# Reordering the sync queue's per-slot work (input load, two DMA transposes, output store) and the waits that gate it in the steady loop

A Trainium2 kernel in raw Bass, reviewed for correctness before it was run.

## The reference

~~~python
import numpy as np
import jax
import jax.numpy as jnp
def _softmax(x, axis=-1):
    return jax.nn.softmax(x, axis=axis)
def _gelu(x):
    return jax.nn.gelu(x, approximate=True)
def _silu(x):
    return jax.nn.silu(x)
def _sigmoid(x):
    return jax.nn.sigmoid(x)
def _layernorm(x, axis=-1, eps=1e-5):
    m = jnp.mean(x, axis=axis, keepdims=True)
    v = jnp.var(x, axis=axis, keepdims=True)
    return (x - m) / jnp.sqrt(v + eps)
def _scatter_add(tgt, idx, src, axis=0):
    return tgt.at[idx].add(src)
def _segment_sum(src, seg, n):
    return jax.ops.segment_sum(src, seg, n)
kernel_name = 'mk_adj_preln_d2_adj_512_28f7ba'
def setup_inputs(seed: int = 0):
    np.random.seed(seed)
    _w = jnp.asarray
    def _rec_inputs():
        import jax
        import jax.numpy as jnp
        _gk = jax.random.key(seed)
        x = -0.001547 + 1.001 * jax.random.normal(jax.random.fold_in(_gk, 1), (128, 128, 512), jnp.float32)
        _w = (1.0 + jnp.arange(128, dtype=jnp.float32)) ** -0.5
        _w = _w / _w.mean()
        _pij = jnp.clip(0.125 * _w[:, None] * _w[None, :], 0.0, 1.0)
        _a = jax.random.uniform(jax.random.fold_in(_gk, 2), (128, 128)) < _pij
        _a = jnp.logical_or(_a, jnp.swapaxes(_a, -1, -2))
        _a = jnp.logical_or(_a, jnp.eye(128, dtype=bool))
        _af = _a.astype(jnp.float32)
        _af = _af * jax.random.uniform(jax.random.fold_in(_gk, 3), (128, 128), jnp.float32, 0.05, 0.237401)
        adj = _af
        return x, adj
    x, adj = _rec_inputs()
    def _L0_gnn_setup():
        import jax, jax.numpy as jnp
        import numpy as np
        key = jax.random.key(seed)
        k1, k2, k3, k4 = jax.random.split(key, 4)
        B, D, N = (4, 128, 512)
        scale = 1.0 / np.sqrt(2 * D)
        x = jax.random.normal(k1, (B, D, N), dtype=jnp.float32)
        W1 = jax.random.normal(k2, (D, D), dtype=jnp.float32) * scale
        W2 = jax.random.normal(k3, (D, D), dtype=jnp.float32) * scale
        b = jax.random.normal(k4, (D,), dtype=jnp.float32) * scale
        return {'x': x, 'W1': W1, 'W2': W2, 'b': b}
    _L0_gnn_all = _L0_gnn_setup()
    _L0_gnn_in = {k: v for k, v in _L0_gnn_all.items() if k in ('b', )}
    del _L0_gnn_all
    def _L1_gnn_setup():
        import jax, jax.numpy as jnp
        import numpy as np
        B, N, D = (4, 2048, 512)
        H, HD = (8, 64)
        key = jax.random.key(seed)
        ks = jax.random.split(key, 6)
        x = jax.random.normal(ks[0], (B, N, D), dtype=jnp.float32)
        adj = (jax.random.uniform(ks[1], (N, N)) < 0.1).astype(jnp.float32)
        adj = jnp.maximum(adj, jnp.eye(N, dtype=jnp.float32))
        s = 0.02
        Wq = jax.random.normal(ks[2], (D, H * HD), dtype=jnp.float32) * s
        Wk = jax.random.normal(ks[3], (D, H * HD), dtype=jnp.float32) * s
        Wv = jax.random.normal(ks[4], (D, H * HD), dtype=jnp.float32) * s
        bq = jnp.zeros((H * HD,), dtype=jnp.float32)
        bk = jnp.zeros((H * HD,), dtype=jnp.float32)
        bv = jnp.zeros((H * HD,), dtype=jnp.float32)
        return {'x': x, 'adj': adj, 'Wq': Wq, 'bq': bq, 'Wk': Wk, 'bk': bk, 'Wv': Wv, 'bv': bv}
    _L1_gnn_all = _L1_gnn_setup()
    _L1_gnn_in = {k: v for k, v in _L1_gnn_all.items() if k in ('Wq', 'bq', 'Wk', 'bk', 'Wv', 'bv', )}
    del _L1_gnn_all
    return {
        "x": x,
        "adj": adj,
        "L0_gnn_b": _L0_gnn_in["b"],
        "L1_gnn_Wq": _L1_gnn_in["Wq"],
        "L1_gnn_bq": _L1_gnn_in["bq"],
        "L1_gnn_Wk": _L1_gnn_in["Wk"],
        "L1_gnn_bk": _L1_gnn_in["bk"],
        "L1_gnn_Wv": _L1_gnn_in["Wv"],
        "L1_gnn_bv": _L1_gnn_in["bv"],
    }
def reference(x, adj, L0_gnn_b, L1_gnn_Wq, L1_gnn_bq, L1_gnn_Wk, L1_gnn_bk, L1_gnn_Wv, L1_gnn_bv):
    import jax
    import jax.numpy as jnp
    def _L0_gnn_ref(x, W1, W2, b):
        import jax, jax.numpy as jnp
        import numpy as np
        A = jnp.einsum('od,bdn->bon', W1, x)
        C = jnp.einsum('od,bdn->bon', W2, x) + b[None, :, None]
        pre = A[:, :, None, :] + (C - A)[:, :, :, None]
        out = jnp.max(jax.nn.relu(pre), axis=-1)
        return out
    def _L1_gnn_ref(x, adj, Wq, bq, Wk, bk, Wv, bv):
        import jax, jax.numpy as jnp
        import numpy as np
        B, N, D = (4, 2048, 512)
        H, HD = (8, 64)
        b, n, _ = x.shape
        q = (x @ Wq + bq).reshape(b, n, H, HD)
        k = (x @ Wk + bk).reshape(b, n, H, HD)
        v = (x @ Wv + bv).reshape(b, n, H, HD)
        scores = jnp.einsum('bihd,bjhd->bhij', q, k) / jnp.sqrt(jnp.float32(HD))
        mask = jnp.where(adj == 0, jnp.float32(-1000000000.0), jnp.float32(0.0))
        scores = scores + mask[None, None, :, :]
        weights = jax.nn.softmax(scores, axis=-1)
        out = jnp.einsum('bhij,bjhd->bihd', weights, v)
        return out.reshape(b, n, H * HD)
    h = jnp.maximum(_layernorm(x, axis=-1), 0.0)
    x = x + _L0_gnn_ref(h, adj, adj, L0_gnn_b)
    h = jnp.maximum(_layernorm(x, axis=-1), 0.0)
    x = x + _L1_gnn_ref(h, adj, L1_gnn_Wq, L1_gnn_bq, L1_gnn_Wk, L1_gnn_bk, L1_gnn_Wv, L1_gnn_bv)
    return x
_drawn_inputs = setup_inputs
def setup_inputs(seed=0):
    import zlib
    import numpy as np
    out = dict(_drawn_inputs(seed))
    spreads = {'L1_gnn_bq': (0.0, 0.8), 'L1_gnn_bk': (0.0, 0.8), 'L1_gnn_bv': (0.0, 0.302)}
    factors = {'L0_gnn_b': 3.242, 'L1_gnn_Wq': 8.0, 'L1_gnn_Wk': 8.0}
    for name, (base, spread) in spreads.items():
        noise = np.random.default_rng([zlib.crc32(name.encode()), seed]).standard_normal(out[name].shape)
        drawn = base * np.exp(spread * noise) if base else spread * noise
        out[name] = jnp.asarray(drawn.astype(out[name].dtype))
    for name, factor in factors.items():
        out[name] = (out[name] * factor).astype(out[name].dtype)
    return out
~~~

## The kernel before

This version passed the check below.

~~~python
from contextlib import ExitStack
import numpy as np
import concourse.bass as bass
from concourse import mybir
ALU = mybir.AluOpType
ACT = mybir.ActivationFunctionType
F32 = mybir.dt.float32
F16 = mybir.dt.float16
U32 = mybir.dt.uint32
AX = mybir.AxisListType
P = 128
H, HD = 8, 64
GROUP = 4
RING = 8
H_SCALE = 2.0 ** 11
W_SCALE = 2.0 ** 14
P_SCALE = 2.0 ** -21
BIAS_SHARE = 2.0 ** -8
EXP_BITS = 0x7F800000
LOAD_AHEAD, MOMENTS_AHEAD, NORM_AHEAD, TURN_AHEAD, PREP_AHEAD, X1_AHEAD = 8, 6, 5, 5, 4, 1
ATTN_BEHIND, OUT_BEHIND = 5, 6
def graph_layers(nc, x, adj, b0, wq, bq, wk, bk, wv, bv, out):
    B, N, D = x.shape
    assert N == P and D == H * HD and B % (2 * GROUP) == 0
    KC = D // P
    VW = HD + 1
    VP = HD + 2
    with ExitStack() as ctx:
        def sb(name, shape, dt=F32):
            return ctx.enter_context(nc.sbuf_tensor(name, shape, dt))
        def ps(name, shape, dt=F32):
            return ctx.enter_context(nc.psum_tensor(name, shape, dt))
        def sem(name):
            return ctx.enter_context(nc.semaphore(name))
        ident = sb("ident", [P, P])
        ones = sb("ones", [P, P])
        adj_sb = sb("adj_sb", [P, P])
        mask8 = sb("mask8", [P, P])
        adjT = sb("adjT", [P, 2, P], F16)
        w_raw = sb("w_raw", [P, 3, KC, D])
        w16 = sb("w16", [P, 3, 2, KC, D], F16)
        bqk = sb("bqk", [P, 2, KC])
        b0_col = sb("b0_col", [P, 1])
        bv_rows = sb("bv_rows", [P, D])
        peak = sb("peak", [P, 4])
        peak_all = sb("peak_all", [P, 4])
        peak_min = sb("peak_min", [P, 4])
        pow2 = sb("pow2", [P, 4])
        pow2_inv = sb("pow2_inv", [P, 4])
        pow2_inv15 = sb("pow2_inv15", [P, 4])
        pow2_invx = sb("pow2_invx", [P, 4])
        up = sb("up", [P, 4])
        down = sb("down", [P, 4])
        undo = sb("undo", [P, 3])
        redo = sb("redo", [P, 2])
        score_scale = sb("score_scale", [P, 1])
        bqk_peak = sb("bqk_peak", [P, 2])
        w_peak = sb("w_peak", [P, 2])
        bqk_up = sb("bqk_up", [P, 2, KC])
        minus_half = sb("minus_half", [P, 1])
        eps = sb("eps", [P, 1])
        plus_minus = sb("plus_minus", [P, 2])
        x_in = sb("x_in", [P, RING, D])
        xbv = sb("xbv", [P, D])
        x1 = sb("x1", [P, RING, D])
        y = sb("y", [P, 2, D])
        stats = sb("stats", [P, 2, 6])
        mean_var = sb("mean_var", [P, 2, 2])
        var_eps = sb("var_eps", [P, 2, 1])
        inv_std = sb("inv_std", [P, 2, 1])
        h_mul = sb("h_mul", [P, 2, 2])
        h_add = sb("h_add", [P, 2, 1])
        h32 = sb("h32", [P, 2, D])
        h16 = sb("h16", [P, 4, 2, D], F16)
        hT = sb("hT", [P, 2, 2, KC, GROUP, P], F16)
        a_max = sb("a_max", [P, RING, 1])
        c_col = sb("c_col", [P, RING, 1])
        qk32 = sb("qk32", [P, 2, GROUP * P])
        qkT = sb("qkT", [P, 2, 2, 2, KC, GROUP, P], F16)
        v16 = sb("v16", [P, 2, 2, GROUP, H, VP], F16)
        masked = sb("masked", [P, H, P])
        row_max = sb("row_max", [P, H])
        shifted = sb("shifted", [P, H, P])
        probs = sb("probs", [P, H, P])
        probs16 = sb("probs16", [P, 2, H, P], F16)
        probsT = sb("probsT", [P, 2, H, P], F16)
        inv_sum = sb("inv_sum", [P, 2, H // 2])
        out_scale = sb("out_scale", [P, 2, H // 2])
        attn = sb("attn", [P, 2, D])
        proj = ps("proj", [P, 4, 512])
        A_BANK, V_BANK = 2, 3
        sc = ps("sc", [P, 2, 512])
        o_ps = ps("o_ps", [P, 2, 512])
        o_view = o_ps[:, :, 0:H // 2 * VW].rearrange("p t (h e) -> p t h e", e=VW)
        x_loaded = [sem(f"x_loaded{i}") for i in range(RING)]
        y_stored = [sem(f"y_stored{i}") for i in range(2)]
        adj_loaded, bias_loaded = sem("adj_loaded"), sem("bias_loaded")
        w_loaded = [sem(f"w_loaded{j}") for j in range(3)]
        ident_step, pool_const = sem("ident_step"), sem("pool_const")
        peak_done, peak_all_done, scale_step, scale_done = sem("peak_done"), sem("peak_all_done"), sem("scale_step"), sem("scale_done")
        w_peak_done, down_done, undo_done, redo_done, bias_done, score_scale_done = (
            sem("w_peak_done"), sem("down_done"), sem("undo_done"), sem("redo_done"), sem("bias_done"), sem("score_scale_done"))
        mask_done, adjT_ready, heads_done, rests_done = sem("mask_done"), sem("adjT_ready"), sem("heads_done"), sem("rests_done")
        bn_done, mv_done, norm_step, norm_done = sem("bn_done"), sem("mv_done"), sem("norm_step"), sem("norm_done")
        h32_done, h_head_done, h_rest_done = sem("h32_done"), sem("h_head_done"), sem("h_rest_done")
        hT_done = [sem(f"hT_done{i}") for i in range(GROUP)]
        a_ready, a_evac = sem("a_ready"), sem("a_evac")
        qk_ready, qk_evac, qk_head_done, qk_rest_done = sem("qk_ready"), sem("qk_evac"), sem("qk_head_done"), sem("qk_rest_done")
        v_ready, v_head_done, v_evac = sem("v_ready"), sem("v_head_done"), sem("v_evac")
        s_ready, masked_done, max_done, shifted_done, probs_done = (
            sem("s_ready"), sem("masked_done"), sem("max_done"), sem("shifted_done"), sem("probs_done"))
        probs_head_done, probs_rest_done, probsT_done = sem("probs_head_done"), sem("probs_rest_done"), sem("probsT_done")
        o_ready, inv_sum_done, out_scale_done, o_evac = sem("o_ready"), sem("inv_sum_done"), sem("out_scale_done"), sem("o_evac")
        c_done, xc_done, x1_done, y_done = sem("c_done"), sem("xc_done"), sem("x1_done"), sem("y_done")
        def wait(eng, s, count):
            if not isinstance(count, int) or count > 0:
                eng.wait_ge(s, count)
        def in_range(base, k):
            return not isinstance(base, int) or 0 <= base + k < B
        def qk_place(k, u, part):
            return qkT[:, k // GROUP % 2, part, u // KC, u % KC, :, :].rearrange("p g n -> p (g n)")
        MATRICES = (3, 0, 2, 1)
        TAIL = [(B, k) for k in range(-ATTN_BEHIND, 0)]
        pairs_of_banks = (sc, proj[:, 0:2, :])
        def wait_transposed(eng, base, k):
            eng.wait_ge(hT_done[k % GROUP], 4 * (base + k - k % GROUP) + 16)
        def slots(eng, slot, after_first=None):
            for k in range(RING):
                slot(0, k)
                if k == 0 and after_first:
                    after_first()
            with eng.Fori(RING, B - 2 * RING + 1, RING) as base:
                for k in range(RING):
                    slot(base, k)
            for k in range(RING):
                slot(B - RING, k)
        block = ctx.enter_context(nc.Block())
        @block.sync
        def _(sp):
            def load(base, k):
                if in_range(base, k):
                    wait(sp, x1_done, base + k - RING + 1)
                    sp.dma_start(x_in[:, k % RING, :], x[base + k, :, :]).then_inc(x_loaded[k % RING], 16)
            def store(base, k):
                if in_range(base, k):
                    sp.wait_ge(y_done, base + k + 1)
                    sp.dma_start(out[base + k, :, :], y[:, k % 2, :]).then_inc(y_stored[k % 2], 16)
            load(0, 0)
            sp.dma_start(adj_sb[:, :], adj).then_inc(adj_loaded, 16)
            for k in range(1, PREP_AHEAD):
                load(0, k)
            for j, w in ((0, wq), (2, wv), (1, wk)):
                sp.dma_start(w_raw[:, j, :, :], w.rearrange("(c p) n -> p c n", p=P)).then_inc(w_loaded[j], 16)
            for k in range(PREP_AHEAD, LOAD_AHEAD):
                load(0, k)
            def transpose(base, k):
                if in_range(base, k):
                    sp.dma_start_transpose(
                        hT[:, k // GROUP % 2, :, :, k % GROUP, :].rearrange("p s c n -> p (s c) n"),
                        h16[:, k % 4, :, :].rearrange("p s n -> p (s n)")).then_inc(hT_done[k % GROUP], 16)
            def transpose_probs(base, k):
                if in_range(base, k):
                    sp.dma_start_transpose(probsT[:, :, :, :].rearrange("p s h n -> p (s h) n"),
                                           probs16[:, :, :, :].rearrange("p s h n -> p (s h n)")).then_inc(probsT_done, 16)
            def slot(base, k):
                store(base, k - OUT_BEHIND)
                if isinstance(base, int):
                    if in_range(base, k + TURN_AHEAD):
                        m = base + k + TURN_AHEAD
                        sp.wait_ge(h_rest_done, m + 1)
                        wait(sp, qk_ready, 2 * (m - m % GROUP - GROUP))
                        wait(sp, v_ready, m + 1 - 2 * GROUP)
                transpose(base, k + TURN_AHEAD)
                if isinstance(base, int) and in_range(base, k - ATTN_BEHIND):
                    sp.wait_ge(probs_rest_done, base + k - ATTN_BEHIND + 1)
                    wait(sp, o_ready, base + k - ATTN_BEHIND)
                transpose_probs(base, k - ATTN_BEHIND)
                load(base, k + LOAD_AHEAD)
            for k in range(TURN_AHEAD):
                sp.wait_ge(h_rest_done, k + 1)
                transpose(0, k)
            slots(sp, slot)
            for k in range(-ATTN_BEHIND, 0):
                sp.wait_ge(probs_rest_done, B + k + 1)
                sp.wait_ge(o_ready, B + k)
                transpose_probs(B, k)
                store(B, k - 1)
            store(B, -1)
            for k in range(2):
                sp.wait_ge(y_stored[k], 16 * (B // 2))
        @block.gpsimd
        def _(pool):
            pool.memset(ident[:, :], 0.0).then_inc(ident_step, 1)
            pool.memset(minus_half[:, :], -0.5).then_inc(pool_const, 1)
            pool.memset(eps[:, :], 1e-5).then_inc(pool_const, 1)
            pool.memset(plus_minus[:, 0:1], H_SCALE).then_inc(pool_const, 1)
            pool.memset(plus_minus[:, 1:2], -H_SCALE).then_inc(pool_const, 1)
            pool.wait_ge(ident_step, 1)
            pool.affine_select(out=ident[:, :], in_=ident[:, :], compare_op=ALU.not_equal, fill=1.0, base=0,
                               pattern=[[-1, P]], channel_multiplier=1).then_inc(ident_step, 1)
            pool.wait_ge(pool_const, 4)
            def norm_scales(base, k):
                if in_range(base, k):
                    r = k % 2
                    m = base + k
                    pool.wait_ge(mv_done, m + 1)
                    pool.tensor_tensor(var_eps[:, r, :], mean_var[:, r, 1:2], eps[:, :], ALU.add).then_inc(norm_step, 1)
                    pool.wait_ge(norm_step, 3 * m + 1)
                    pool.tensor_tensor(inv_std[:, r, :], var_eps[:, r, :], minus_half[:, :],
                                       ALU.pow).then_inc(norm_step, 1)
                    pool.wait_ge(norm_step, 3 * m + 2)
                    wait(pool, h_head_done, m - 1)
                    wait(pool, h32_done, m - 1)
                    pool.tensor_tensor(h_mul[:, r, :], inv_std[:, r, :].to_broadcast([P, 2]), plus_minus[:, :],
                                       ALU.mult).then_inc(norm_step, 1)
                    pool.wait_ge(norm_step, 3 * m + 3)
                    pool.tensor_tensor(h_add[:, r, :], mean_var[:, r, 0:1], h_mul[:, r, 1:2],
                                       ALU.mult).then_inc(norm_done, 1)
            def rest(base, k):
                if in_range(base, k):
                    pool.wait_ge(h32_done, base + k + 1)
                    pool.wait_ge(h_head_done, base + k + 1)
                    if in_range(base, k - 4):
                        pool.wait_ge(a_ready, base + k - 3)
                        wait_transposed(pool, base, k - 4)
                    pool.tensor_tensor(h16[:, k % 4, 1, :], h32[:, k % 2, :], h16[:, k % 4, 0, :],
                                       ALU.subtract).then_inc(h_rest_done, 1)
            def finish(base, k):
                if in_range(base, k):
                    m = base + k
                    pool.wait_ge(o_evac, m + 1)
                    pool.wait_ge(x1_done, m + 1)
                    wait(pool, y_stored[k % 2], (m - k % 2) * 8)
                    pool.tensor_tensor(y[:, k % 2, :], attn[:, k % 2, :], x1[:, k % RING, :],
                                       ALU.add).then_inc(y_done, 1)
            def add_c(base, k):
                if in_range(base, k):
                    m = base + k
                    wait(pool, y_done, m - RING + 1)
                    wait(pool, x1_done, m)
                    pool.tensor_tensor(xbv[:, :], x_in[:, k % RING, :], bv_rows[:, :], ALU.add).then_inc(xc_done, 1)
                    pool.wait_ge(xc_done, m + 1)
                    pool.wait_ge(c_done, m + 1)
                    pool.tensor_tensor(x1[:, k % RING, :], xbv[:, :],
                                       c_col[:, k % RING, :].to_broadcast([P, D]), ALU.add).then_inc(x1_done, 1)
            def qk_rest(base, k, u):
                if in_range(base, k):
                    count = 2 * (base + k) + u % 2 + 1
                    pool.wait_ge(qk_evac, count)
                    pool.wait_ge(qk_head_done, count)
                    pool.tensor_tensor(qk_place(k, u, 1), qk32[:, u % 2, :], qk_place(k, u, 0),
                                       ALU.subtract).then_inc(qk_rest_done, 1)
            def peak_over_rows(i):
                c = MATRICES[i]
                pool.wait_ge(peak_done, i + 1)
                pool.partition_all_reduce(peak_all[:, c:c + 1], peak[:, c:c + 1], P,
                                          bass.bass_isa.ReduceOp.max).then_inc(peak_all_done, 1)
            norm_scales(0, 0)
            peak_over_rows(0)
            norm_scales(0, 1)
            rest(0, 0)
            norm_scales(0, 2)
            rest(0, 1)
            norm_scales(0, 3)
            rest(0, 2)
            peak_over_rows(1)
            rest(0, 3)
            peak_over_rows(2)
            norm_scales(0, 4)
            rest(0, 4)
            norm_scales(0, 5)
            peak_over_rows(3)
            pool.wait_ge(bias_loaded, 64)
            for k in range(X1_AHEAD):
                add_c(0, k)
            assert (NORM_AHEAD, MOMENTS_AHEAD) == (5, 6)
            def slot(base, k):
                u = 2 * (k % GROUP)
                add_c(base, k + X1_AHEAD)
                rest(base, k + NORM_AHEAD)
                qk_rest(base, k, u)
                norm_scales(base, k + MOMENTS_AHEAD)
                qk_rest(base, k, u + 1)
                finish(base, k - OUT_BEHIND)
            slots(pool, slot)
            for k in range(-OUT_BEHIND, 0):
                finish(B, k)
        @block.scalar
        def _(act):
            def normalise(base, k):
                if in_range(base, k):
                    m = base + k
                    act.wait_ge(norm_done, m + 1)
                    wait(act, h_rest_done, m - 1)
                    if in_range(base, k - 4):
                        act.wait_ge(a_ready, m - 3)
                        wait_transposed(act, base, k - 4)
                    args = dict(scale=h_mul[:, k % 2, 0:1], bias=h_add[:, k % 2, :])
                    nc.scalar.activation(h32[:, k % 2, :], x_in[:, k % RING, :], ACT.Relu, **args).then_inc(h32_done, 1)
                    nc.scalar.activation(h16[:, k % 4, 0, :], x_in[:, k % RING, :], ACT.Relu, **args).then_inc(h_head_done, 1)
            def qk_out(base, k, u):
                if in_range(base, k):
                    count = 2 * (base + k) + u % 2 + 1
                    if isinstance(base, int) and base == 0 and k % GROUP % 2 == 0 and k < GROUP:
                        act.wait_ge(bias_done, u // KC + 1)
                    act.wait_ge(qk_ready, count)
                    place = proj[:, u % 2, :]
                    bias = bqk_up[:, u // KC, u % KC:u % KC + 1]
                    nc.scalar.activation(qk_place(k, u, 0), place, ACT.Identity, scale=P_SCALE, bias=bias).then_inc(qk_head_done, 1)
                    wait(act, qk_rest_done, count - 2)
                    nc.scalar.activation(qk32[:, u % 2, :], place, ACT.Identity, scale=P_SCALE, bias=bias).then_inc(qk_evac, 1)
            def v_head(base, k):
                if in_range(base, k):
                    act.wait_ge(v_ready, base + k + 1)
                    nc.scalar.activation(v16[:, 0, k // GROUP % 2, k % GROUP, :, 0:HD],
                                         proj[:, V_BANK, :].rearrange("p (h d) -> p h d", d=HD),
                                         ACT.Copy, scale=P_SCALE).then_inc(v_head_done, 1)
            def exps(base, k):
                if in_range(base, k):
                    m = base + k
                    act.wait_ge(shifted_done, m + 1)
                    wait(act, probsT_done, m * 16)
                    nc.scalar.activation(probs16[:, 0, :, :], shifted[:, :, :], ACT.Exp, scale=HD ** -0.5).then_inc(probs_head_done, 1)
                    wait(act, probs_rest_done, m)
                    nc.scalar.activation(probs[:, :, :], shifted[:, :, :], ACT.Exp, scale=HD ** -0.5).then_inc(probs_done, 1)
            def c_of(base, k):
                if in_range(base, k):
                    m = base + k
                    if isinstance(base, int) and m == 0:
                        act.wait_ge(down_done, 1)
                    act.wait_ge(a_evac, m + 1)
                    wait(act, x1_done, m - RING + 1)
                    nc.scalar.activation(c_col[:, k % RING, :], a_max[:, k % RING, :], ACT.Relu, scale=down[:, 3:4],
                                         bias=b0_col[:, :]).then_inc(c_done, 1)
            def w_head(j, batch):
                act.wait_ge(scale_done, batch + 1)
                nc.scalar.activation(w16[:, j, 0, :, :], w_raw[:, j, :, :], ACT.Identity, scale=up[:, j:j + 1]).then_inc(heads_done, 1)
            act.dma_start(b0_col[:, :], b0.rearrange("(p a) -> p a", a=1)).then_inc(bias_loaded, 16)
            act.dma_start(bqk[:, 0, :], bq.rearrange("(c p) -> p c", p=P), allow_slow_non_contiguous=True).then_inc(bias_loaded, 16)
            act.dma_start(bqk[:, 1, :], bk.rearrange("(c p) -> p c", p=P), allow_slow_non_contiguous=True).then_inc(bias_loaded, 16)
            act.dma_start(bv_rows[:, :], bv.partition_broadcast(P)).then_inc(bias_loaded, 16)
            normalise(0, 0)
            act.wait_ge(scale_done, 1)
            act.wait_ge(adjT_ready, 1)
            nc.scalar.activation(adjT[:, 0, :], proj[:, A_BANK, 0:P], ACT.Identity, scale=up[:, 3:4]).then_inc(heads_done, 1)
            for k in range(1, PREP_AHEAD):
                normalise(0, k)
            w_head(0, 1)
            normalise(0, 4)
            w_head(2, 2)
            act.wait_ge(bias_loaded, 64)
            for k in range(X1_AHEAD):
                c_of(0, k)
            def slot(base, k):
                u = 2 * (k % GROUP)
                v_head(base, k - 1)
                c_of(base, k + X1_AHEAD)
                normalise(base, k + NORM_AHEAD)
                qk_out(base, k, u)
                exps(base, k - ATTN_BEHIND)
                qk_out(base, k, u + 1)
            slots(act, slot, after_first=lambda: w_head(1, 3))
            v_head(B, -1)
            for graph in TAIL:
                exps(*graph)
        @block.vector
        def _(dve):
            def stats_of(base, k):
                if in_range(base, k):
                    m = base + k
                    dve.wait_ge(x_loaded[k % RING], 16 * 1 + (m - k % RING) * 2)
                    nc.vector.bn_stats(stats[:, k % 2, :], x_in[:, k % RING, :]).then_inc(bn_done, 1)
            def moments_wait(base, k):
                if in_range(base, k):
                    dve.wait_ge(bn_done, base + k + 1)
                    wait(dve, norm_done, base + k - 1)
            def moments_of(base, k):
                if in_range(base, k):
                    nc.vector.bn_aggr(mean_var[:, k % 2, :], stats[:, k % 2, :]).then_inc(mv_done, 1)
            def adjacency_out(base, k):
                if in_range(base, k):
                    m = base + k
                    dve.wait_ge(a_ready, m + 1)
                    wait(dve, c_done, m - RING + 1)
                    nc.vector.tensor_reduce(a_max[:, k % RING, :], proj[:, A_BANK, :], AX.X, ALU.max).then_inc(a_evac, 1)
            def v_rest(base, k):
                if in_range(base, k):
                    dve.wait_ge(v_head_done, base + k + 1)
                    nc.vector.scalar_tensor_tensor(
                        v16[:, 1, k // GROUP % 2, k % GROUP, :, 0:HD],
                        proj[:, V_BANK, :].rearrange("p (h d) -> p h d", d=HD), P_SCALE,
                        v16[:, 0, k // GROUP % 2, k % GROUP, :, 0:HD], ALU.mult, ALU.subtract).then_inc(v_evac, 1)
            def probs_rest(base, k):
                if in_range(base, k):
                    dve.wait_ge(probs_head_done, base + k + 1)
                    dve.wait_ge(probs_done, base + k + 1)
                    nc.vector.tensor_tensor(probs16[:, 1, :, :], probs[:, :, :], probs16[:, 0, :, :],
                                            ALU.subtract).then_inc(probs_rest_done, 1)
            def softmax_shift(base, k, banks=sc):
                if in_range(base, k):
                    m = base + k
                    wait(dve, shifted_done, m)
                    dve.wait_ge(s_ready, m + 1)
                    nc.vector.scalar_tensor_tensor(masked[:, :, :], banks[:, :, :].rearrange("p t (h n) -> p (t h) n", n=P),
                                                   score_scale[:, :], mask8[:, :].unsqueeze(1).to_broadcast([P, H, P]),
                                                   ALU.mult, ALU.add).then_inc(masked_done, 1)
                    dve.wait_ge(masked_done, m + 1)
                    nc.vector.tensor_reduce(row_max[:, :], masked[:, :, :], AX.X, ALU.max).then_inc(max_done, 1)
                    dve.wait_ge(max_done, m + 1)
                    wait(dve, probs_done, m)
                    nc.vector.tensor_tensor(shifted[:, :, :], masked[:, :, :],
                                            row_max[:, :].unsqueeze(2).to_broadcast([P, H, P]), ALU.subtract).then_inc(shifted_done, 1)
            def attention_out(base, k):
                if in_range(base, k):
                    m = base + k
                    dve.wait_ge(o_ready, m + 1)
                    nc.vector.reciprocal(inv_sum[:, :, :], o_view[:, :, :, HD]).then_inc(inv_sum_done, 1)
                    dve.wait_ge(inv_sum_done, m + 1)
                    nc.vector.tensor_scalar(out_scale[:, :, :], inv_sum[:, :, :], undo[:, 2:3], None,
                                            ALU.mult).then_inc(out_scale_done, 1)
                    dve.wait_ge(out_scale_done, m + 1)
                    wait(dve, y_done, m - 1)
                    nc.vector.tensor_tensor(attn[:, k % 2, :].rearrange("p (t h d) -> p t h d", t=2, d=HD),
                                            o_view[:, :, :, 0:HD],
                                            out_scale[:, :, :].unsqueeze(3).to_broadcast([P, 2, H // 2, HD]),
                                            ALU.mult).then_inc(o_evac, 1)
            def moments(k):
                stats_of(0, k)
                moments_wait(0, k)
                moments_of(0, k)
            def w_peak_of(j, i):
                dve.wait_ge(w_loaded[j], 16)
                flat = w_raw[:, j, :, :].rearrange("p c n -> p (c n)")
                if j == 2:
                    nc.vector.tensor_reduce(peak[:, 2:3], flat, AX.X, ALU.max, apply_absolute_value=True).then_inc(peak_done, 1)
                    return
                nc.vector.tensor_reduce(w_peak[:, j:j + 1], flat, AX.X, ALU.max, apply_absolute_value=True).then_inc(w_peak_done, 1)
                dve.wait_ge(w_peak_done, 2 + j)
                nc.vector.scalar_tensor_tensor(peak[:, j:j + 1], bqk_peak[:, j:j + 1], BIAS_SHARE, w_peak[:, j:j + 1],
                                               ALU.mult, ALU.max).then_inc(peak_done, 1)
            def scales_of(i):
                c = slice(MATRICES[i], MATRICES[i] + 1)
                dve.wait_ge(peak_all_done, i + 1)
                nc.vector.tensor_scalar(peak_min[:, c], peak_all[:, c], 2.0 ** -40, None, ALU.max).then_inc(scale_step, 1)
                dve.wait_ge(scale_step, 5 * i + 1)
                nc.vector.tensor_scalar(pow2[:, c].bitcast(U32), peak_min[:, c].bitcast(U32), EXP_BITS, None,
                                        ALU.bitwise_and).then_inc(scale_step, 1)
                dve.wait_ge(scale_step, 5 * i + 2)
                nc.vector.reciprocal(pow2_inv[:, c], pow2[:, c]).then_inc(scale_step, 1)
                dve.wait_ge(scale_step, 5 * i + 3)
                nc.vector.tensor_scalar(pow2_inv15[:, c], pow2_inv[:, c], 1.5, None, ALU.mult).then_inc(scale_step, 1)
                dve.wait_ge(scale_step, 5 * i + 4)
                nc.vector.tensor_scalar(pow2_invx[:, c].bitcast(U32), pow2_inv15[:, c].bitcast(U32), EXP_BITS, None,
                                        ALU.bitwise_and).then_inc(scale_step, 1)
                dve.wait_ge(scale_step, 5 * i + 5)
                nc.vector.tensor_scalar(down[:, c], pow2[:, c], 1.0 / (W_SCALE * H_SCALE), None, ALU.mult).then_inc(down_done, 1)
                nc.vector.tensor_scalar(up[:, c], pow2_invx[:, c], W_SCALE, None, ALU.mult).then_inc(scale_done, 1)
            def projection_scales(j, i):
                dve.wait_ge(down_done, i + 1)
                nc.vector.tensor_scalar(undo[:, j:j + 1], down[:, j:j + 1], 1.0 / P_SCALE, None, ALU.mult).then_inc(undo_done, 1)
                if j < 2:
                    dve.wait_ge(scale_done, i + 1)
                    nc.vector.tensor_scalar(redo[:, j:j + 1], up[:, j:j + 1], H_SCALE * P_SCALE, None, ALU.mult).then_inc(redo_done, 1)
                    dve.wait_ge(redo_done, j + 1)
                    nc.vector.tensor_scalar(bqk_up[:, j, :], bqk[:, j, :], redo[:, j:j + 1], None, ALU.mult).then_inc(bias_done, 1)
            def w_rest(j, i):
                dve.wait_ge(heads_done, i + 1)
                nc.vector.scalar_tensor_tensor(w16[:, j, 1, :, :].rearrange("p c n -> p (c n)"),
                                               w_raw[:, j, :, :].rearrange("p c n -> p (c n)"), up[:, j:j + 1],
                                               w16[:, j, 0, :, :].rearrange("p c n -> p (c n)"),
                                               ALU.mult, ALU.subtract).then_inc(rests_done, 1)
            moments(0)
            dve.wait_ge(adj_loaded, 16)
            nc.vector.tensor_reduce(peak[:, 3:4], adj_sb[:, :], AX.X, ALU.max, apply_absolute_value=True).then_inc(peak_done, 1)
            moments(1)
            scales_of(0)
            moments(2)
            dve.wait_ge(scale_done, 1)
            dve.wait_ge(heads_done, 1)
            nc.vector.scalar_tensor_tensor(adjT[:, 1, :], proj[:, A_BANK, 0:P], up[:, 3:4], adjT[:, 0, :],
                                           ALU.mult, ALU.subtract).then_inc(rests_done, 1)
            nc.vector.tensor_scalar(mask8[:, :], adj_sb[:, :], 0.0, -8e9, ALU.is_equal, ALU.mult).then_inc(mask_done, 1)
            nc.vector.memset(v16[:, 0, :, :, :, HD:VW].rearrange("p a g h e -> p (a g h) e"), 1.0).then_inc(mask_done, 1)
            moments(3)
            dve.wait_ge(bias_loaded, 64)
            nc.vector.tensor_reduce(bqk_peak[:, :], bqk[:, :, :], AX.X, ALU.max, apply_absolute_value=True).then_inc(w_peak_done, 1)
            adjacency_out(0, 0)
            w_peak_of(0, 1)
            adjacency_out(0, 1)
            scales_of(1)
            adjacency_out(0, 2)
            w_peak_of(2, 2)
            w_rest(0, 1)
            projection_scales(0, 1)
            adjacency_out(0, 3)
            moments(4)
            scales_of(2)
            w_peak_of(1, 3)
            w_rest(2, 2)
            projection_scales(2, 2)
            moments(5)
            scales_of(3)
            projection_scales(1, 3)
            dve.wait_ge(mask_done, 2)
            dve.wait_ge(undo_done, 3)
            def k_rest():
                w_rest(1, 3)
                nc.vector.tensor_tensor(score_scale[:, :], undo[:, 0:1], undo[:, 1:2], ALU.mult).then_inc(score_scale_done, 1)
                dve.wait_ge(score_scale_done, 1)
            def slot(base, k):
                softmax_shift(base, k - ATTN_BEHIND)
                v_rest(base, k - 1)
                stats_of(base, k + MOMENTS_AHEAD)
                moments_wait(base, k + MOMENTS_AHEAD)
                adjacency_out(base, k + PREP_AHEAD)
                moments_of(base, k + MOMENTS_AHEAD)
                probs_rest(base, k - ATTN_BEHIND)
                attention_out(base, k - OUT_BEHIND)
            slots(dve, slot, after_first=k_rest)
            v_rest(B, -1)
            softmax_shift(*TAIL[0], pairs_of_banks[0])
            for i, (base, k) in enumerate(TAIL):
                if i + 1 < len(TAIL):
                    softmax_shift(*TAIL[i + 1], pairs_of_banks[(i + 1) % 2])
                probs_rest(base, k)
                attention_out(base, k - 1)
            attention_out(*TAIL[-1])
        @block.tensor
        def _(pe):
            PAIRS = ((0, 0), (0, 1), (1, 0))
            def adjacency(base, k):
                if in_range(base, k):
                    pe.wait_ge(h_rest_done, base + k + 1)
                    wait(pe, a_evac, base + k)
                    for i, (s, t) in enumerate(PAIRS):
                        last = nc.tensor.matmul(proj[:, A_BANK, :], adjT[:, s, :], h16[:, k % 4, t, :],
                                                start=(i == 0), stop=(i == 2))
                    last.then_inc(a_ready, 1)
            def qk_chunk(base, k, u):
                if in_range(base, k):
                    if u == 0:
                        for i in range(GROUP):
                            wait_transposed(pe, base, k + i)
                    if isinstance(base, int) and base == 0 and k < GROUP:
                        pe.wait_ge(rests_done, 2 if u < KC else 4)
                    wait(pe, qk_evac, 2 * (base + k) - 1 + u % 2)
                    j, col = u // KC, u % KC
                    for c in range(KC):
                        for i, (s, t) in enumerate(PAIRS):
                            last = nc.tensor.matmul(proj[:, u % 2, :], w16[:, j, s, c, col * P:(col + 1) * P],
                                                    hT[:, k // GROUP % 2, t, c, :, :].rearrange("p g n -> p (g n)"),
                                                    start=(c == 0 and i == 0), stop=(c == KC - 1 and i == 2))
                    last.then_inc(qk_ready, 1)
            def v_rows(base, k):
                if in_range(base, k):
                    if isinstance(base, int) and base + k == 0:
                        pe.wait_ge(rests_done, 3)
                    wait(pe, v_evac, base + k)
                    for c in range(KC):
                        for i, (s, t) in enumerate(PAIRS):
                            last = nc.tensor.matmul(proj[:, V_BANK, :], hT[:, k // GROUP % 2, s, c, k % GROUP, :],
                                                    w16[:, 2, t, c, :], start=(c == 0 and i == 0),
                                                    stop=(c == KC - 1 and i == 2))
                    last.then_inc(v_ready, 1)
            def scores(base, k, banks=sc):
                if in_range(base, k):
                    m = base + k
                    pe.wait_ge(qk_rest_done, 2 * (m - k % GROUP + GROUP))
                    if banks is sc:
                        wait(pe, masked_done, m)
                    for c in range(KC):
                        for i, (s, t) in enumerate(PAIRS):
                            for half in range(2):
                                rows = slice(half * HD, half * HD + HD)
                                last = nc.tensor.matmul(banks[:, half, c * P:(c + 1) * P],
                                                        qkT[rows, k // GROUP % 2, s, 0, c, k % GROUP, :],
                                                        qkT[rows, k // GROUP % 2, t, 1, c, k % GROUP, :],
                                                        start=(i == 0), stop=(i == 2))
                    last.then_inc(s_ready, 1)
            def probs_times_v(base, k):
                if in_range(base, k):
                    m = base + k
                    pe.wait_ge(probsT_done, (m + 1) * 16)
                    pe.wait_ge(v_evac, m + 1)
                    wait(pe, o_evac, m)
                    for h in range(H):
                        for i, (s, t) in enumerate(PAIRS):
                            w = HD if t else VW
                            last = nc.tensor.matmul(o_view[:, h // 4, h % 4, 0:w], probsT[:, s, h % 2 * 4 + h // 2, :],
                                                    v16[:, t, k // GROUP % 2, k % GROUP, h, 0:w],
                                                    start=(i == 0), stop=(i == 2))
                    last.then_inc(o_ready, 1)
            pe.wait_ge(ident_step, 2)
            pe.wait_ge(adj_loaded, 16)
            nc.tensor.transpose(proj[:, A_BANK, 0:P], adj_sb[:, :], ident[:, :]).then_inc(adjT_ready, 1)
            pe.wait_ge(rests_done, 1)
            for k in range(PREP_AHEAD):
                adjacency(0, k)
            def slot(base, k):
                u = 2 * (k % GROUP)
                scores(base, k - ATTN_BEHIND)
                qk_chunk(base, k, u)
                qk_chunk(base, k, u + 1)
                probs_times_v(base, k - OUT_BEHIND)
                adjacency(base, k + PREP_AHEAD)
                v_rows(base, k)
            slots(pe, slot)
            scores(*TAIL[0])
            pe.wait_ge(qk_evac, 2 * B)
            scores(*TAIL[1], pairs_of_banks[1])
            probs_times_v(B, -OUT_BEHIND)
            for i, (base, k) in enumerate(TAIL):
                if i + 2 < len(TAIL):
                    pe.wait_ge(masked_done, base + k + 1)
                    scores(*TAIL[i + 2], pairs_of_banks[i % 2])
                probs_times_v(base, k)
_INS = ["x", "adj", "L0_gnn_b", "L1_gnn_Wq", "L1_gnn_bq", "L1_gnn_Wk", "L1_gnn_bk", "L1_gnn_Wv", "L1_gnn_bv"]
def kernel(**inputs):
    import concourse.bacc as _bacc
    from concourse.bass_utils import run_bass_kernel_spmd as _run
    nc = _bacc.Bacc("TRN2", target_bir_lowering=False, num_devices=1)
    arrays, args = {}, []
    for name in _INS:
        a = np.ascontiguousarray(inputs[name])
        arrays[f"in_{name}"] = a
        args.append(nc.dram_tensor(f"in_{name}", a.shape, mybir.dt.from_np(a.dtype), kind="ExternalInput").ap())
    out = nc.dram_tensor("out_x", inputs["x"].shape, F32, kind="ExternalOutput").ap()
    graph_layers(nc, *args, out)
    r = _run(nc, [arrays], core_ids=[0])
    return r.results[0]["out_x"]
~~~

## The change

The sync engine's slot used to begin by waiting for the finished output of graph m-6, so the next load and both transposes queued behind the pool's last add. The new version gates the steady-loop slot on `o_evac` of that graph, issues the input load first, then the probability transpose, then the h transpose. The store moves one graph further back (`STORE_BEHIND = 7`). A new wait on `h_rest_done` in the vector engine's `attention_out` lets this single `o_evac` wait also cover the operands of the h transpose and the reuse of the input ring.

~~~diff
--- before.py
+++ after.py
@@ -17,9 +17,9 @@
 P_SCALE = 2.0 ** -21
 BIAS_SHARE = 2.0 ** -8
 EXP_BITS = 0x7F800000
 LOAD_AHEAD, MOMENTS_AHEAD, NORM_AHEAD, TURN_AHEAD, PREP_AHEAD, X1_AHEAD = 8, 6, 5, 5, 4, 1
-ATTN_BEHIND, OUT_BEHIND = 5, 6
+ATTN_BEHIND, OUT_BEHIND, STORE_BEHIND = 5, 6, 7
 def graph_layers(nc, x, adj, b0, wq, bq, wk, bk, wv, bv, out):
     B, N, D = x.shape
     assert N == P and D == H * HD and B % (2 * GROUP) == 0
     KC = D // P
@@ -162,30 +162,34 @@
                 if in_range(base, k):
                     sp.dma_start_transpose(probsT[:, :, :, :].rearrange("p s h n -> p (s h) n"),
                                            probs16[:, :, :, :].rearrange("p s h n -> p (s h n)")).then_inc(probsT_done, 16)
             def slot(base, k):
-                store(base, k - OUT_BEHIND)
                 if isinstance(base, int):
-                    if in_range(base, k + TURN_AHEAD):
-                        m = base + k + TURN_AHEAD
-                        sp.wait_ge(h_rest_done, m + 1)
-                        wait(sp, qk_ready, 2 * (m - m % GROUP - GROUP))
-                        wait(sp, v_ready, m + 1 - 2 * GROUP)
-                transpose(base, k + TURN_AHEAD)
+                    load(base, k + LOAD_AHEAD)
+                else:
+                    sp.wait_ge(o_evac, base + k - OUT_BEHIND + 1)
+                    sp.dma_start(x_in[:, k % RING, :], x[base + k + LOAD_AHEAD, :, :]).then_inc(x_loaded[k % RING], 16)
                 if isinstance(base, int) and in_range(base, k - ATTN_BEHIND):
                     sp.wait_ge(probs_rest_done, base + k - ATTN_BEHIND + 1)
                     wait(sp, o_ready, base + k - ATTN_BEHIND)
                 transpose_probs(base, k - ATTN_BEHIND)
-                load(base, k + LOAD_AHEAD)
+                if isinstance(base, int) and in_range(base, k + TURN_AHEAD):
+                    m = base + k + TURN_AHEAD
+                    sp.wait_ge(h_rest_done, m + 1)
+                    wait(sp, qk_ready, 2 * (m - m % GROUP - GROUP))
+                    wait(sp, v_ready, m + 1 - 2 * GROUP)
+                transpose(base, k + TURN_AHEAD)
+                store(base, k - STORE_BEHIND)
             for k in range(TURN_AHEAD):
                 sp.wait_ge(h_rest_done, k + 1)
                 transpose(0, k)
             slots(sp, slot)
             for k in range(-ATTN_BEHIND, 0):
                 sp.wait_ge(probs_rest_done, B + k + 1)
                 sp.wait_ge(o_ready, B + k)
                 transpose_probs(B, k)
-                store(B, k - 1)
+                store(B, k - 2)
+            store(B, -2)
             store(B, -1)
             for k in range(2):
                 sp.wait_ge(y_stored[k], 16 * (B // 2))
         @block.gpsimd
@@ -412,8 +416,10 @@
                                             row_max[:, :].unsqueeze(2).to_broadcast([P, H, P]), ALU.subtract).then_inc(shifted_done, 1)
             def attention_out(base, k):
                 if in_range(base, k):
                     m = base + k
+                    if in_range(base, k + OUT_BEHIND + NORM_AHEAD):
+                        dve.wait_ge(h_rest_done, m + OUT_BEHIND + NORM_AHEAD + 1)
                     dve.wait_ge(o_ready, m + 1)
                     nc.vector.reciprocal(inv_sum[:, :, :], o_view[:, :, :, HD]).then_inc(inv_sum_done, 1)
                     dve.wait_ge(inv_sum_done, m + 1)
                     nc.vector.tensor_scalar(out_scale[:, :, :], inv_sum[:, :, :], undo[:, 2:3], None,
~~~

## The check

The check is the build for the chip, then a run in the instruction-level simulator with its race detector on. The run must end, and the outputs must be finite and agree with the reference within bounds. The ways it can end:

A. it passes
B. a data race: two accesses to the same memory (SBUF, PSUM or DRAM) that nothing orders, a PSUM bank conflict among them
C. a semaphore race: a wait that different increments can meet, or an increment or clear that is not ordered with a wait and can change what the wait sees
D. deadlock or hang: instructions wait on each other for ever, whether the build finds the cycle, the simulator stops, or the run times out
E. NaN or inf turns up in an output or on the way
F. wrong values: finite, but they differ from the reference by more than the check allows
G. a read of memory that was never written or still holds another tile's data, or an access out of bounds
H. the build refuses the kernel: no space, an operand or instruction that the hardware rules do not allow, or a check of the builder such as low-precision accumulation
I. the chip stops the program with an error

## The review, before the run

Write m = base + k for the slot. B = 128, and the dynamic loop runs base = 8..112.

**Input ring, least trusted.** The loop's load drops its `x1_done` wait and overwrites `x_in[:, k % RING, :]`, which holds graph m, with graph m+8.
- The only gate is `sp.wait_ge(o_evac, base + k - OUT_BEHIND + 1)`, which means `o_evac` of graph m-6.
- `attention_out(m-6)` now waits for `h_rest_done` ≥ (m-6)+6+5+1 = m+6, so `rest(m+5)` is done.
- In the pool's slot, `add_c(base, k + X1_AHEAD)` precedes that `rest`. Its `wait(pool, x1_done, m)`, called for m+1, proves graph m's `x1` is complete, and so the pool's read of `x_in`.
- Both ScalarE reads of graph m are covered by `rest(m)`, which waits on `h32_done` and `h_head_done`. `bn_stats(m)` is earlier on VectorE.
- Closed. The highest index is 112+7+8 = 127.

**hT.** `transpose(m+5)` needs three things.
- h16 must be complete: the new wait covers exactly graph m+5.
- The old hT group must be free. The required `qk_ready` reaches slot m at most, and the required `v_ready` reaches graph m-3. `attention_out` waits on `o_ready(m-6)`, and PE issues `probs_times_v(m-6)` after both slot-m `qk_chunk` calls and after `v_rows(m-1)`.
- The earlier transfer on the same `hT_done` semaphore (graph m+1) must have landed. `rest(m+5)` waited for it through `wait_transposed`.

**probs16 and probsT.** On VectorE, `probs_rest(m-5)` precedes `attention_out(m-6)` in the slot, so `o_evac` implies it. `o_ready(m-6)` frees `probsT`. The old version already relied on a later instruction of one engine signalling for an earlier one: `probs_rest` before `o_evac`, and `rest` before `y_done`.

**Ordering lost with the `y_done` gate.** The sync queue no longer learns of the pool's `norm_scales(m+6)`, its slot-m `qk_rest` calls or `finish(m-6)` before loading.
- `stats` reuse: `bn_stats(m+8)` overwrites what `bn_aggr(m+6)` read. The aggregate precedes `o_evac(m-6)` on VectorE, so `x_loaded` still carries the order.
- `mean_var` has its own `norm_done` wait, `qk32` has `qk_rest_done`, and `attn` has `y_done`.

**Stores.** The prologue stores graph 0, the loop 1..112 and the last block 113..120. The tail stores B-7..B-3 in its loop, then B-2 and B-1. Each graph is stored once, so each `y_stored` reaches 1024. The parity of k-7 matches the graph's because base is even. `finish(m-6)` needs the store of m-8, which sync slot m-1 issues.

**Deadlock.** VectorE's new wait in slot m needs the pool's `rest(m+5)`.
- That needs ScalarE's `normalise(m+5)` in slot m, PE slot m-1 at the latest, and the transpose of m+1 from sync slot m-4.
- The pool reaches slot m after `finish(m-7)`, which needs VectorE slot m-1. Nothing points back to `attention_out(m-6)`.
- Prologue: the load now comes first and waits for graph k's `x1`, from pool slot k-1. The h transpose waits behind `probs_rest(k-5)`, but the first user of its result is several slots later. The first new wait (slot 6) asks for 12, which `rest(11)` in pool slot 6 supplies.
- Last block: `in_range` drops the wait past graph 127, and the sync queue uses explicit waits there.
- Tail: `finish(B-1)` needs the store of B-3, issued at k = -1 after the last probability transpose. That transpose needs `o_ready(B-2)`, which does not depend on that store.

**Semaphores.** `o_evac` and `h_rest_done` each have one producing engine and only gain waiters. `x_loaded`, `probsT_done` and `y_stored` still have one transfer in flight each.

**Transposes.** Both stay on the sync queue. The Trainium skill's DMA page describes corruption between different transposing streams, and here there is one.

**PSUM and numerics.** No bank guard, shape, dtype or arithmetic changes.

A 0.89, B 0.04, C 0.02, D 0.03, E 0.002, F 0.008, G 0.003, H 0.005, I 0.002

Forecast: A.

## The result

The version passed the check.

## Which parts matter

Each of these was run through the same check:

- the change without its part at lines 166 to 173 (from `store(base, k - OUT_BEHIND)`) of the kernel before: failed with a data race ("RaceCondition: Single-core race (core 0) / WRITE(hT) without proper synchronization with prior op WRITE(hT) that updates hT_done1 to 32, but this WRITE only waited on hT_done1 >= 16. Both are SDMA packets (numbered per (queue, engine) ring, over the whole run, in the order their producers registered them): prior is packets on HWDGE queue of SP (qSPDynamicHW) engines 0,1,2,3,4,5,6,7,8,9,10,11,12,13,14,15 (#17 on engine 0); current is packets on HWDGE queue of SP (qSPDynamicHW) engines 0,1,2,3,4,5,6,7,8,9,10,11,12,13,14,15 (#18 on engine 0): the two DMAs s")
- the change without its part at lines 178 to 178 (from `load(base, k + LOAD_AHEAD)`) of the kernel before: failed with a data race ("RaceCondition: Single-core race (core 0) / WRITE(x_in) without proper synchronization with prior op WRITE(x_in) that updates x_loaded0 to 32, but this WRITE only waited on x_loaded0 >= 16. Both are SDMA packets (numbered per (queue, engine) ring, over the whole run, in the order their producers registered them): prior is packets on HWDGE queue of SP (qSPDynamicHW) engines 0,1,2,3,4,5,6,7,8,9,10,11,12,13,14,15 (#17 on engine 0); current is packets on HWDGE queue of SP (qSPDynamicHW) engines 0,1,2,3,4,5,6,7,8,9,10,11,12,13,14,15 (#18 on engine 0): same rin")
- the change without its part at lines 416 to 416 (from `dve.wait_ge(o_ready, m + 1)`) of the kernel before: failed with a data race ("RaceCondition: Single-core race (core 0) / READ(h16) without proper synchronization with prior op WRITE(h16) which is Pool instruction #131, but this READ is only synchronized with Pool instructions through #126. The current op is SDMA packets on HWDGE queue of SP (qSPDynamicHW) engines 0,1,2,3,4,5,6,7,8,9,10,11,12,13,14,15 (#39 on engine 0). / Prior Instruction I-702 :  PL TensorTensor wait:S[hT_done1]>=R[Pool_tmp_699] out=[dt.float16@h16_set+1536:[[4096, 128], [1, 512]]] in=[dt.float32@h32_set+512:[[1024, 128], [1, 512]], dt.float16@h16_set+1024:[[4096")

## Why

In the steady loop every DMA the sync queue issues before the store depends on one wait: `sp.wait_ge(o_evac, base + k - OUT_BEHIND + 1)`. With m = base + k, that is the end of `attention_out(m-6)`, which VectorE executes in its slot m.

**h16, the operand of the h transpose.** `transpose(m+5)` reads what Pool's `rest(m+5)` writes in Pool slot m. The new `dve.wait_ge(h_rest_done, m + OUT_BEHIND + NORM_AHEAD + 1)` puts exactly that graph before `o_evac`. The run without it decides this point: it failed on READ(h16) at SP transfer #39.

Counting SP transfers from 0:
- 17 precede the slots (8 input loads, the adjacency, 3 weights, 5 h transposes).
- Slots 0 to 4 issue 2 each, slots 5 and 6 issue 3 each, and slot 7 issues 4, which makes 37.
- In the first loop slot (m = 8), #37 is the load, #38 the probability transpose and #39 the h transpose of graph 13.

The report agrees: the wait on `hT_done1` and the address `h16_set+1536` both fit 13 % 4 = 1.

It also shows how near the order without the new wait came. VectorE's `probs_rest(3)` waits for `exps(3)`. ScalarE runs that after `normalise(13)`, which waits for `norm_scales(13)` in Pool slot 7. After it Pool issues one `qk_rest`, `finish(1)`, the two adds of `add_c(9)`, then `rest(13)`. That is five instructions, the distance from #126 to #131.

**x_in.** The loop load writes graph m+8 over graph m without its own `x1_done` wait. `add_c(m)` runs in Pool slot m-1, ahead of `norm_scales(m+5)`. The chain above therefore already orders it before `o_evac(m-6)`, even without the new wait. In the failing run the load at #37 was not the one reported.

**probs16 and probsT.** In VectorE's slot `probs_rest(base, k - ATTN_BEHIND)` stands before `attention_out(base, k - OUT_BEHIND)`, so `o_evac(m-6)` implies `probs_rest(m-5)`. `attention_out` also waits for `o_ready(m-6)`, the last read of `probsT`. Swapping those two slot lines would remove the first cover (not run).

**hT.** The tightest case is m+5 a multiple of 4, where the old group must be read through PE slot m's `qk_chunk`. Both chunks stand before `probs_times_v(m-6)` in PE order, so `o_ready(m-6)` covers them. The earlier transfer on the same `hT_done` semaphore is covered by `wait_transposed` inside `rest(m+5)`.

**Stores.** `STORE_BEHIND = 7` gives graph 0 in the first block, 1 to 112 in the loop, 113 to 120 in the last block and 121 to 127 in the tail. Each graph is stored once.

**Progress.** The new wait in VectorE slot m needs Pool slot m as far as `rest`. Pool enters that slot after `finish(m-7)`, which needs `o_evac(m-7)` from VectorE slot m-1. Nothing there needs `attention_out(m-6)`.

**What the runs do not settle.** The runs without lines 166 to 173 and without line 178 test no gate. The first leaves two `transpose(base, k + TURN_AHEAD)` calls in a slot, the second two loads. In slot 0 these are #17 and #18, the pairs reported, on `hT_done1` and `x_loaded0`. They show only that those two parts belong together. The covers for `x_in`, `probsT` and `hT` rest on reading the code and on the clean pass; no run removed them one by one.

## On a chip

No run on a chip is shown, so neither correctness there nor any gain in time from the new order is established. Silent corruption between two transposing streams, described in the Trainium skill's DMA page, should not arise, because the code issues both kinds of transpose from the sync queue; this rests on that page and the code.

## The review in hindsight

The forecast was right. The step that decided it was "h16 must be complete: the new wait covers exactly graph m+5", and the run without that wait failed on this very read.

The argument for the input ring holds, but the ranking was off. The review named the input ring as least trusted and rested its safety on the new wait. `o_evac(m-6)` already covered the ring: VectorE's `probs_rest(m-5)` waits for ScalarE's `exps(m-5)`, which follows `normalise(m+5)`, which waits for a `norm_scales` that Pool issues after `add_c(m)`. Following that chain to its end would have shown that it stops one `qk_rest`, one `finish` and one `add_c` short of `rest(m+5)`. The h transpose was therefore the place with no other cover and deserved the rank given to the load.

## What to carry to other kernels

When several waits are replaced by one wait on another event, list every operand and every reused buffer of the DMAs behind it, and trace for each the last instruction that event really implies on each engine. A chain can cover almost everything and stop a few instructions short: here, without the new wait, it reached Pool #126 where #131 was needed. When a run with a part left out fails, check first whether the partial edit merely issues the same DMA twice, because such a failure says nothing about the gates.
